# A change to a kernel

A Trainium2 kernel in raw Bass. Each change is traced through the code before it is run; then its result is given, and at the end why.

## The inputs

From the reference program:

~~~python
kernel_name = 'mk_decoder_preln_d2_seqx_r8_7fb845'
~~~

The reference program's inputs, by name, type and shape:

~~~text
x: float32 [64, 64, 256]
ctx_2048: float32 [64, 64, 256]
L0_attn_mu_r: float32 [256]
L0_attn_mu_k: float32 [256]
L0_attn_mu_v: float32 [256]
L0_attn_wkv_w: float32 [256]
L0_attn_wkv_u: float32 [256]
L0_attn_Wr: float32 [256, 256]
L0_attn_Wk: float32 [256, 256]
L0_attn_Wv: float32 [256, 256]
L0_attn_Wo: float32 [256, 256]
L0_xattn_w_in: float32 [192, 64]
L0_xattn_b_in: float32 [192]
L0_xattn_w_out: float32 [64, 64]
L0_xattn_b_out: float32 [64]
L0_xattn_w_ct: float32 [64, 64]
L0_xattn_b_ct: float32 [64]
L0_ffn_w_gate_up: float32 [2048, 256]
L0_ffn_w_proj: float32 [256, 1024]
L1_attn_Wq: float32 [256, 256]
L1_attn_bq: float32 [256]
L1_attn_Wk: float32 [256, 256]
L1_attn_bk: float32 [256]
L1_attn_Wv: float32 [256, 256]
L1_attn_bv: float32 [256]
L1_attn_Wo: float32 [256, 256]
L1_attn_bo: float32 [256]
L1_ffn_Wr: float32 [256, 8]
L1_ffn_Wg: float32 [8, 256, 256]
L1_ffn_Wu: float32 [8, 256, 256]
L1_ffn_Wd: float32 [8, 256, 256]
~~~

## The kernel

This version passes the check below. Parts that the changes do not touch are left out, as marked.

~~~python
from contextlib import ExitStack
import numpy as np
import concourse.bass as bass
from concourse import mybir
F32 = mybir.dt.float32
BF16 = mybir.dt.bfloat16
ALU = mybir.AluOpType
ACT = mybir.ActivationFunctionType
AX = mybir.AxisListType
P = 128
SEQS, T, D = 64, 64, 256
PAIRS = SEQS * T // P
NT = D // P
S2 = P // T
HW = 8
HD = T // HW
NH = 16
# ... lines 18 to 21 left out
GROUP = 64
E8 = 8
PARTS_R = 2
REGION = SEQS * T // PARTS_R
BLOCKS = 2 * REGION // P + E8 - 1
EPS_LN = 1e-5
EPS_F32 = float(np.finfo(np.float32).eps)
# ... lines 29 to 34 left out
C_EPS = C_LOWER + E8 * E8
C_MHALF = C_EPS + 1
C_ONE = C_MHALF + 1
C_BEFORE = C_ONE + 1
C_ONES = C_BEFORE + P
C_UPTO = C_ONES + P
# ... lines 41 to 48 stand in the diff
    c[:, C_ID:C_ID + P] = np.eye(P)
    for h in range(8):
        c[row // DH == h, C_H16 + h] = DH ** -0.5
    for mt in range(NT):
        i = mt * P + row[:, None]
        j = mt * BAND + np.arange(WIN)[None, :]
        c[:, C_BAND + mt * WIN:C_BAND + (mt + 1) * WIN] = np.where(abs(i - j) <= BAND, 0.0, -BIG)
    c[:, C_CAUSAL:C_CAUSAL + T] = np.where(np.arange(T)[None, :] <= row[:, None] % T, 0.0, -BIG)
    i, j = np.divmod(np.arange(E8 * E8), E8)
    c[:, C_LOWER:C_LOWER + E8 * E8] = (j < i).astype(np.float32)[None, :]
    c[:, C_EPS] = EPS_LN
    c[:, C_MHALF] = -0.5
    c[:, C_ONE] = 1.0
    c[:, C_BEFORE:C_BEFORE + P] = np.triu(np.ones((P, P)), 1)
    c[:, C_ONES:C_ONES + P] = 1.0
# ... lines 64 to 71 stand in the diff
def wait(eng, sem, value):
    if isinstance(value, int) and value <= 0:
        return
    eng.wait_ge(sem, value)
def over(eng, n, step):
    step(0, 0, True, False)
# ... lines 78 to 83 left out
def by_parity(i, u, each=16):
    return ((i - u) * (each // 2)) + each if not isinstance(i, int) else (i // 2 + 1) * each
def broadcast_row(dram, offset, n):
    return bass.AP(dram.tensor, offset, [[0, P], [1, n]])
def by_tile(to, vector):
    return [(to[:, t:t + 1], vector[t * P:(t + 1) * P].rearrange("(p a) -> p a", a=1)) for t in range(NT)]
class Core:
    def __init__(self, nc, ctx):
# ... lines 92 to 95 left out
        self.c = self.sb("const_sb", [P, C_ALL])
        self.ps = ctx.enter_context(nc.psum_tensor("ps", [P, 8, 512], F32))
# ... lines 98 to 100 left out
    def sb(self, name, shape, dt=F32, ctx=None):
        return (ctx or self.ctx).enter_context(self.nc.sbuf_tensor(name, shape, dt))
    def sem(self, name):
        self.sems.append(self.nc.alloc_semaphore(name=name))
        return self.sems[-1]
# ... lines 106 to 110 left out
def normalise(nc, v, core, out, p, width=1):
# ... lines 112 to 117 left out
class Finish:
    def __init__(self, core, name, ctx):
        self.core = core
# ... lines 121 to 124 left out
        self.made = core.sem(f"{name}_made")
        self.rstd = core.sem(f"{name}_rstd")
    def statistics(self, nc, v, p, u):
        v.wait_ge(self.made, nth(p, 3, 1))
        nc.vector.bn_stats(self.bst[:], self.xnew[u][:]).then_inc(self.made, 1)
        v.wait_ge(self.made, nth(p, 3, 2))
        nc.vector.tensor_scalar(self.core.x[:, p, :], self.xnew[u][:], 1.0, None, ALU.mult)
        nc.vector.bn_aggr(self.agg[:], self.bst[:]).then_inc(self.made, 1)
    def reciprocal_std(self, nc, g, p):
        g.wait_ge(self.made, nth(p, 3, 3))
# ... lines 135 to 141 left out
def begin_loads(core, name, loads):
    landed = core.nc.alloc_semaphore(name=name)
    with core.nc.Block() as block:
        @block.sync
        def _(sp):
            for to, of in loads:
                sp.dma_start(to, of).then_inc(landed, 16)
    return landed, 16 * len(loads)
def load_x(core, x_dram, const_dram, first, others, zeros, tiles):
    nc = core.nc
    parts, each = 4, PAIRS // 4
    with ExitStack() as ctx:
        bst = core.sb("load_bst", [P, PAIRS, 6], ctx=ctx)
        var = core.sb("load_var", [P, PAIRS], ctx=ctx)
        landed = [core.sem(f"load_x{i}") for i in range(parts)]
        consts, cleared = core.sem("load_constants"), core.sem("load_cleared")
# ... lines 158 to 160 left out
        rows = x_dram.rearrange("(n s) t d -> (s t) n d", s=S2)
# ... lines 162 to 164 left out
        with nc.Block() as block:
            @block.sync
            def _(sp):
                sp.dma_start(core.c[:], const_dram).then_inc(consts, 16)
                for to, of in first:
                    sp.dma_start(to, of).then_inc(weights[0], 16)
# ... lines 171 to 180 left out
            def _(a):
                for i in range(parts):
                    a.dma_start(core.x[:, i * each:(i + 1) * each, :],
                                rows[:, i * each:(i + 1) * each, :]).then_inc(landed[i], 16)
                for i in range(1, len(tiles), 2):
                    a.wait_ge(turned, i + 1)
                    to, of = copy_tile(i)
                    nc.scalar.activation(to, of, ACT.Copy).then_inc(copied[1], 1)
            @block.vector
            def _(v):
                for z in zeros:
                    nc.vector.memset(z, 0.0).then_inc(cleared, 1)
                for p in range(PAIRS):
                    if p % each == 0:
                        v.wait_ge(landed[p // each], 16)
# ... lines 196 to 203 left out
            def _(g):
                g.wait_ge(cleared, len(zeros))
                for to, of in others:
                    g.dma_start(to, of).then_inc(weights[1], 16)
# ... lines 208 to 214 left out
def wide_attention(core, name, ctx_dram, w=None):
    nc, c, ps = core.nc, core.c, core.ps
    banded = w is not None
    NHS = S2 * HW
# ... lines 219 to 226 left out
    ROWS = 6
    PARTS = 3
    R_MAX = 96
    MX = HW * NT
    with ExitStack() as ctx:
        def sb(n, shape, dt=F32):
            return core.sb(f"{name}_{n}", shape, dt, ctx=ctx)
        def sem(n):
            return core.sem(f"{name}_{n}")
        def per_buffer(n):
            return [[sem(f"{n}{u}{s}") for s in range(S2)] for u in range(2)]
# ... lines 238 to 240 left out
        parts = sb("parts", [P, 2, PARTS, D], BF16)
        rest = sb("rest", [P, 2, D])
        scratch = [core.nc.dram_tensor(f"{name}_rows{u}", (2, P, ROWS, D), BF16).ap() for u in range(2)]
        qp = [[sb(f"qp{u}{s}", [P, HW, D], BF16) for s in range(S2)] for u in range(2)]
        kp = [[sb(f"kp{u}{s}", [P, HW, D], BF16) for s in range(S2)] for u in range(2)]
        mx = [sb(f"mx{s}", [P, MX]) for s in range(S2)]
# ... lines 247 to 280 left out
        with nc.Block() as block:
            @block.sync
            def _(sp):
                def load_context(p, u):
                    if banded:
                        wait(sp, gated, 2 * (p - 1))
                        to = enc[u][:]
                    else:
                        wait(sp, v_made, p - 1)
                        to = qk[u][:, 1, :]
                    sp.dma_start(to, ctx_dram.rearrange("(n s) t d -> n (s t) d", s=S2)[p]).then_inc(landed[u], 16)
                def store(p, u):
                    sp.wait_ge(left_over, 2 * (p + 1))
                    at = 0
                    for part, n in Q_ROWS:
                        src = parts[:, 0, part, :].rearrange("p (a d) -> p a d", a=1).broadcast_to([P, n, D])
                        sp.dma_start(scratch[u][0, :, at:at + n, :], src).then_inc(stored[u], 16)
                        at += n
                    at = 0
                    for n in K_ROWS:
                        sp.dma_start(scratch[u][1, :, at:at + n, :], parts[:, 1, 0:n, :]).then_inc(stored[u], 16)
                        at += n
                def place(p, u, s):
                    if s == 0:
                        sp.wait_ge(stored[u], by_parity(p, u, 96))
                    else:
                        wait(sp, scores_t, idx(p - 2, HW * (s + 1)))
                    for m, to in enumerate((qp, kp)):
                        for a in range(QUADS // 2):
                            src = scratch[u][m].rearrange("(g h d) r x -> h (d r) g x", g=QUAD, h=QUADS)[s * QUADS // 2 + a]
                            sp.dma_start(to[u][s][0:ROWS * HD, a * QUAD:(a + 1) * QUAD, :], src).then_inc(placed[u][s], 16)
                def place_maxima(p, u, s):
                    sp.wait_ge(max_kept, run(p, s) + 1)
                    for part in range(PARTS):
                        row = qp[u][s][R_MAX + part:R_MAX + part + 1, :, :].rearrange("a h (m n) -> a (h m) n", n=P)
                        sp.dma_start(row, mrow[s][part * MX:(part + 1) * MX, :]).then_inc(rows_in[u][s], 16)
# ... lines 317 to 332 left out
                sp.wait_ge(preset, 1)
                sp.wait_ge(k_preset, 1)
# ... lines 335 to 708 left out
def gated_mlp(core, name, chunks, gate_w, up_w, down_w, router=None, out_dram=None, landed=None):
    nc, c, ps = core.nc, core.c, core.ps
    moe = router is not None
    C = chunks
    BANK_G, BANK_D, BANK_X, BANK_L = 0, 2, 4, 5
    TURN, EVAC, ROUTE = (2, 3, 4) if moe else (0, 0, 2)
    with ExitStack() as ctx:
        def sb(n, shape, dt=F32):
            return core.sb(f"{name}_{n}", shape, dt, ctx=ctx)
        def sem(n):
            return core.sem(f"{name}_{n}")
# ... lines 720 to 726 left out
        if moe:
# ... lines 728 to 734 left out
            logits, routed, route_exp, added = sem("logits"), sem("routed"), sem("route_exp"), sem("added")
            left = [sem(f"out_left{u}") for u in range(2)]
            ROUTED = 12
        else:
            parts = [sb(f"parts{u}", [P, 3, NT, P], BF16) for u in range(2)]
# ... lines 740 to 744 left out
            squared, summed, ms_made, inv_made = sem("squared"), sem("summed"), sem("ms"), sem("inv")
# ... lines 746 to 749 left out
        with nc.Block() as block:
            @block.tensor
            def _(pe):
# ... lines 753 to 758 left out
                def gate_up(p, u, j):
# ... lines 760 to 763 left out
                    rows = [xt[u][:, kt, :] for kt in range(NT)] if moe else [parts[u][:, n, kt, :] for n in range(3) for kt in range(NT)]
# ... lines 765 to 820 left out
            def _(a):
                def keep_x(p, u):
# ... lines 823 to 826 left out
                    to = xt[u if moe else 0]
                    nc.scalar.activation(to[:].rearrange("p a b -> p (a b)"), ps[:, BANK_X, 0:NT * P], ACT.Copy).then_inc(x_ready, 1)
                def middle_part(p, u):
                    a.wait_ge(left_over, 2 * p + 1)
                    nc.scalar.activation(parts[u][:, 1, :, :], rest[:], ACT.Copy).then_inc(rounded, 1)
# ... lines 832 to 857 left out
            def _(v):
# ... lines 859 to 868 left out
                def first_rest(p, u):
                    v.wait_ge(x_ready, p + 1)
                    wait(v, left_over, 2 * p)
                    nc.vector.tensor_tensor(rest[:], xt[0][:], parts[u][:, 0, :, :], ALU.subtract).then_inc(left_over, 1)
                def last_part(p, u):
                    v.wait_ge(rounded, p + 1)
                    nc.vector.tensor_tensor(parts[u][:, 2, :, :], rest[:], parts[u][:, 1, :, :], ALU.subtract).then_inc(left_over, 1)
                def add_expert(p, u, j):
                    v.wait_ge(downed, idx(p, j) + 1)
                    if j == 0:
                        v.wait_ge(routed, nth(p, ROUTED, ROUTED))
                        wait(v, left[u], by_parity(p - 2, u) if not isinstance(p, int) or p >= 2 else 0)
                        old = core.x[:, p, :]
                    else:
                        v.wait_ge(added, idx(p, j))
                        old = acc[u][:]
                    nc.vector.scalar_tensor_tensor(out=acc[u][:], in0=ps[:, BANK_D + j % 2, 0:D], scalar=wt[u][:, j:j + 1],
                                                   in1=old, op0=ALU.mult, op1=ALU.add).then_inc(added, 1)
# ... lines 887 to 911 left out
                def mean_square(p):
                    v.wait_ge(summed, p + 1)
                    nc.vector.tensor_scalar(ms[:], ps[:, BANK_L, 0:1], 1.0 / FF, 4 * EPS_F32, ALU.mult, ALU.add).then_inc(ms_made, 1)
                def new_x(p, u):
                    v.wait_ge(inv_made, p + 1)
                    v.wait_ge(downed, idx(p, C))
                    nc.vector.scalar_tensor_tensor(out=fin.xnew[u][:], in0=ps[:, BANK_D + u, 0:D], scalar=inv[:],
                                                   in1=core.x[:, p, :], op0=ALU.mult, op1=ALU.add).then_inc(fin.made, 1)
# ... lines 920 to 964 left out
            if moe:
                @block.sync
                def _(sp):
                    def step(p, u, first, last):
                        sp.wait_ge(added, idx(p, C))
                        sp.dma_start(out_dram.rearrange("(n s) t d -> n (s t) d", s=S2)[p], acc[u][:]).then_inc(left[u], 16)
                    over(sp, PAIRS, step)
                    for u in range(2):
                        sp.wait_ge(left[u], 16 * (PAIRS // 2))
            else:
                @block.gpsimd
                def _(g):
                    def step(p, u, first, last):
                        for j in range(C):
# ... lines 979 to 982 left out
                            if j == 0:
                                wait(g, summed, p)
# ... lines 985 to 995 left out
WIDE = 1024
TERNARY_SETS = 2 * FF // P * D // WIDE + NT * FF // WIDE
def load_ternary(core, ctx, w_gu, w_proj):
    nat = core.sb("tern_rows", [P, TERNARY_SETS, WIDE], ctx=ctx)
    loads, gu_sets = [], TERNARY_SETS - NT
    for i in range(TERNARY_SETS):
        if i < gu_sets:
            rows = WIDE // D
            src = w_gu.rearrange("(r p) d -> p r d", p=P)[:, i * rows:(i + 1) * rows, :]
# ... lines 1005 to 1008 left out
def ternary_weights(core, ctx, nat, landed):
    nc, ps = core.nc, core.ps
# ... lines 1011 to 1015 left out
    with ExitStack() as stage:
        sb = lambda n, shape, dt=F32: core.sb(f"tern_{n}", shape, dt, ctx=stage)
        half = sb("half", [P, sets, wide], BF16)
        quant = sb("quant", [P, sets, wide], BF16)
        total, thr, nthr = (sb(n, [P, wide // GROUP]) for n in ("total", "thr", "nthr"))
# ... lines 1021 to 1025 left out
        halved, steps, added, turned, copied, id_made = (
            core.sem(f"tern_{n}") for n in ("halved", "steps", "added", "turned", "copied", "ident"))
        tiles = []
        for r in range(gu_rows):
            for kt in range(NT):
                at = r * D + kt * P
                tiles.append((gu_t[:, kt, r * P:(r + 1) * P], at // wide, at % wide))
# ... lines 1033 to 1038 left out
        with nc.Block() as block:
            @block.vector
            def _(v):
                nc.vector.tensor_copy(ident[:], core.ident).then_inc(id_made, 1)
                for i in range(sets):
                    done = lambda k: v.wait_ge(steps, nth(i, PER, k))
                    v.wait_ge(halved, i + 1)
                    nc.vector.tensor_reduce(total[:], groups(half[:, i, :]), AX.X, ALU.add, apply_absolute_value=True).then_inc(steps, 1)
                    done(1)
                    nc.vector.tensor_scalar(scale[:], total[:], 1.0 / GROUP, floor, ALU.mult, ALU.max).then_inc(steps, 1)
# ... lines 1049 to 1057 left out
                    wait(v, added, 2 * (i - 1))
                    nc.vector.tensor_tensor(groups(wh[i % 2][:]), groups(q[:]), spread(scale[:]), ALU.mult).then_inc(steps, 1)
            @block.gpsimd
            def _(g):
                for i in range(sets):
                    g.wait_ge(steps, nth(i, PER, PER))
                    wait(g, added, 2 * i)
                    nc.gpsimd.tensor_tensor(diff[:], wh[i % 2][:], half[:, i, :], ALU.subtract).then_inc(added, 1)
                    g.wait_ge(added, 2 * i + 1)
                    nc.gpsimd.tensor_tensor(quant[:, i, :], half[:, i, :], diff[:], ALU.add).then_inc(added, 1)
            @block.tensor
            def _(pe):
                pe.wait_ge(id_made, 1)
                for n, (_, i, at) in enumerate(tiles):
                    pe.wait_ge(added, 2 * (i + 1))
                    wait(pe, copied, n - 7)
                    nc.tensor.transpose(ps[:, n % 8, 0:P // 2].bitcast(BF16), quant[:, i, at:at + P], ident[:]).then_inc(turned, 1)
# ... lines 1075 to 1090 left out
            loads.append((gu[:, t, :, m * D:(m + 1) * D], of[:, t * P:(t + 1) * P, :].rearrange("e k f -> k e f")))
        loads.append((down[:, t, :, :], wd[:, t * P:(t + 1) * P, :].rearrange("e k f -> k e f")))
    return (router, gu, down), loads
ROWS = BLOCKS * P
ROW = D + 2
CLEAR = 13
# ... lines 1097 to 1131 stand in the diff
    TURNED = {i + 1: [PP + i] for i in range(PP)}
    LOGITS = {i + 2: [PP + i] for i in range(PP)}
    FULL = {(k + 1) * G + 1: PER + k for k in range(PER)}
    EXPS = {n + 1: g for n, g in FULL.items()}
    RANKS = {n + 2: g for n, g in FULL.items()}
    PLACES = {n + 3: g for n, g in FULL.items()}
# ... lines 1138 to 1143 stand in the diff
        def sem(n):
            return core.sem(f"{name}_{n}")
        row = [sb(f"row{k}", [P, PAIRS, ROW]) for k in range(2)]
        xt = [sb(f"xt{u}", [P, NT, P]) for u in range(2)]
        z, ex, prob, rank, chosen, wts, t1, t2 = (
            sb(n, [P, G, E8]) for n in ("z", "ex", "prob", "rank", "chosen", "wts", "t1", "t2"))
        sel, first, second = (sb(n, [P, GROUPS, G, E8]) for n in ("sel", "first", "second"))
        s1, s2 = (sb(n, [P, PP, E8]) for n in ("s1", "s2"))
        start = [sb(f"start{k}", [P, PP]) for k in range(2)]
# ... lines 1153 to 1155 left out
        at = [sb(f"at{k}", [P, PAIRS], I32) for k in range(2)]
        tokens, over_start, n_blocks, upto, ends = (
            sb("tokens", [P, E8]), sb("over_start", [P, E8, REGION // P]), sb("n_blocks", [P, E8]),
            sb("upto", [P, E8, E8]), sb("ends", [P, E8]))
        begin = sb("begin", [P, E8])
        past, expert_f, expert_c = sb("past", [P, BLOCKS, E8]), sb("expert_f", [P, BLOCKS]), sb("expert_c", [P, BLOCKS])
        expert = [sb(f"expert{h}", [P, BLOCKS], I32) for h in range(PARTS_R)]
        xb = [sb(f"xb{r}", [P, ROW]) for r in range(RB)]
        to = [sb(f"to{r}", [P, 1], I32) for r in range(RB)]
        xbt = [sb(f"xbt{u}", [P, NT, P]) for u in range(2)]
        th = [sb(f"tanh{u}", [P, D]) for u in range(2)]
# ... lines 1167 to 1173 stand in the diff
        counted, tabled = sem("counted"), sem("tabled")
        scattered = [sem(f"scattered{h}") for h in range(PARTS_R)]
# ... lines 1176 to 1185 stand in the diff
                order.append(("block", n + 3))
            order += [("pair", p) for p in TURNED.get(n, [])]
        turn = {what: k for k, what in enumerate(order)}
        kept_before = {}
        for k, (what, i) in enumerate(order):
            kept_before[k] = (sum(w == "pair" for w, _ in order[:k]), sum(w == "block" for w, _ in order[:k]))
# ... lines 1192 to 1196 left out
                else:
                    pe.wait_ge(xb_kept, blocks)
        with nc.Block() as block:
            @block.sync
            def _(sp):
                def load_block(n):
# ... lines 1203 to 1226 stand in the diff
                    k = turn["pair", p]
                    pe.wait_ge(normed, p + 1)
                    bank_free(pe, k)
                    for kt in range(NT):
                        mm = nc.tensor.transpose(ps[:, BANK_X + k % 2, kt * P:(kt + 1) * P], row[0][:, p, kt * P:(kt + 1) * P], core.ident)
# ... lines 1232 to 1255 left out
                def count(part):
                    last = (part + 1) * PER - 1
                    pe.wait_ge(routed, ROUTED * (last + 1))
                    n = 0
                    for q in range(part * PER, last + 1):
                        for i in range(G):
                            n += 1
                            mm = nc.tensor.matmul(ps[:, BANK_P, 0:E8], c[:, C_ONES:C_ONES + P], sel[:, q, i, :], start=(n == 1), stop=(n == PP))
                    mm.then_inc(counted, 1)
                def turn_block(n):
                    k = turn["block", n]
                    pe.wait_ge(xb_in[n % RB], 16 * (n // RB + 1))
                    bank_free(pe, k)
                    for kt in range(NT):
                        mm = nc.tensor.transpose(ps[:, BANK_X + k % 2, kt * P:(kt + 1) * P], xb[n % RB][:, kt * P:(kt + 1) * P], core.ident)
                    mm.then_inc(turned, 1)
                def gate_up(n):
# ... lines 1273 to 1275 left out
                    for kt in range(NT):
                        mm = nc.tensor.matmul(ps[:, BANK_G + n % 2, :], xbt[n % 2][:, kt, :], gu[:, kt, bass.ds(e, 1), :].rearrange("p a f -> p (a f)"),
# ... lines 1278 to 1286 left out
                def down_product(n, e):
                    pe.wait_ge(h_kept, n + 1)
                    wait(pe, y_kept, n)
                    for ft in range(NT):
                        mm = nc.tensor.matmul(ps[:, BANK_D, 0:D], ht[n % 2][:, ft, :], down[:, ft, bass.ds(e, 1), :].rearrange("p a f -> p (a f)"),
                                              start=(ft == 0), stop=(ft == NT - 1))
                    mm.then_inc(downed, 1)
                def expert_of(n):
                    part, b = of(n)
                    if b == 0:
                        pe.wait_ge(tabled, TABLE * part + 9)
                    return pe.value_load(expert[part][0:1, b:b + 1], min_val=0, max_val=E8 - 1)
                turn_x(0)
                pe.wait_ge(*landed)
                for p in range(PP):
                    if p + 1 < PP:
# ... lines 1303 to 1328 left out
            def _(a):
                def copy_row(p):
                    a.wait_ge(normed, p + 1)
                    nc.scalar.activation(row[1][:, p, 0:D], row[0][:, p, 0:D], ACT.Copy).then_inc(copied, 1)
# ... lines 1333 to 1353 left out
                for p in range(PP):
# ... lines 1355 to 1374 left out
            def _(v):
                tt = nc.vector.tensor_tensor
                wide = lambda t: t[:].rearrange("p (i a) -> p i a", a=1).broadcast_to([P, G, E8])
                rows = lambda bank: ps[:, bank, 0:G * E8].rearrange("p (i e) -> p i e", e=E8)
                table8 = lambda at_: c[:, at_:at_ + E8 * E8].rearrange("p (i j) -> p i j", i=E8)
                def normalise_x(p):
                    normalise(nc, v, core, row[0][:, p, 0:D], p).then_inc(normed, 1)
                def less_maximum(g):
                    did = lambda k: v.wait_ge(routed, ROUTED * g + k)
                    v.wait_ge(logits, G * (g + 1))
                    nc.vector.tensor_reduce(lmax[:], rows(BANK_L), AX.X, ALU.max).then_inc(routed, 1)
                    did(1)
                    tt(z[:], rows(BANK_L), wide(lmax), ALU.subtract).then_inc(routed, 1)
                def ranks(g):
# ... lines 1389 to 1394 left out
                    tt(prob[:], ex[:], wide(rsum), ALU.mult).then_inc(routed, 1)
# ... lines 1396 to 1399 left out
                    tt(beats[:], of_j, of_i, ALU.is_gt).then_inc(routed, 1)
                    tt(ties[:], of_j, of_i, ALU.is_equal).then_inc(routed, 1)
                    did(7)
                    tt(ties[:], ties[:], lower, ALU.mult).then_inc(routed, 1)
                    did(8)
                    tt(beats[:], beats[:], ties[:], ALU.add).then_inc(routed, 1)
# ... lines 1406 to 1411 left out
                    tt(chosen[:], prob[:], sel[:, g, :, :], ALU.mult).then_inc(routed, 1)
                def choices(g):
# ... lines 1414 to 1419 left out
                    tt(second[:, g, :, :], sel[:, g, :, :], first[:, g, :, :], ALU.subtract).then_inc(routed, 1)
                    did(15)
                    tt(wts[:], chosen[:], wide(rcsum), ALU.mult).then_inc(routed, 1)
                    did(17)
                    tt(t1[:], wts[:], first[:, g, :, :], ALU.mult).then_inc(routed, 1)
                    tt(t2[:], wts[:], second[:, g, :, :], ALU.mult).then_inc(routed, 1)
                    did(18)
                    nc.vector.tensor_reduce(row[0][:, mine, D + 1], t1[:], AX.X, ALU.add).then_inc(routed, 1)
                    did(19)
                    nc.vector.tensor_reduce(row[1][:, mine, D + 1], t2[:], AX.X, ALU.add).then_inc(routed, 1)
                    v.wait_ge(placed, g + 1)
                    did(20)
                    tt(t1[:], rows(BANK_P), first[:, g, :, :], ALU.mult).then_inc(routed, 1)
                    did(21)
                    tt(t2[:], rows(BANK_P), second[:, g, :, :], ALU.mult).then_inc(routed, 1)
# ... lines 1435 to 1438 left out
                def block_table(part):
                    did = lambda k: v.wait_ge(tabled, TABLE * part + k)
                    starts = c[:, C_STARTS:C_STARTS + REGION // P].rearrange("p (a i) -> p a i", a=1).broadcast_to([P, E8, REGION // P])
                    number = c[:, C_BLOCK:C_BLOCK + BLOCKS]
                    of_part = lambda t: t[:, part * PER:(part + 1) * PER, :, :].rearrange("p q i e -> p (q i) e")
                    mine = slice(part * PP, (part + 1) * PP)
                    v.wait_ge(counted, part + 1)
                    nc.vector.tensor_copy(tokens[:], ps[:, BANK_P, 0:E8]).then_inc(tabled, 1)
                    did(1)
                    tt(over_start[:], tokens[:].rearrange("p (e a) -> p e a", a=1).broadcast_to([P, E8, REGION // P]), starts, ALU.is_gt).then_inc(tabled, 1)
# ... lines 1449 to 1451 left out
                    tt(upto[:], table8(C_UPTO), n_blocks[:].rearrange("p (a e) -> p a e", a=1).broadcast_to([P, E8, E8]), ALU.mult).then_inc(tabled, 1)
# ... lines 1453 to 1455 left out
                    tt(past[:], number.rearrange("p (b a) -> p b a", a=1).broadcast_to([P, BLOCKS, E8]),
                       ends[:].rearrange("p (a e) -> p a e", a=1).broadcast_to([P, BLOCKS, E8]), ALU.is_ge).then_inc(tabled, 1)
# ... lines 1458 to 1462 left out
                    nc.vector.tensor_copy(expert[part][:], expert_c[:]).then_inc(tabled, 1)
                    tt(begin[:], ends[:], n_blocks[:], ALU.subtract).then_inc(tabled, 1)
                    did(10)
                    by_pair = begin[:].rearrange("p (a e) -> p a e", a=1).broadcast_to([P, PP, E8])
                    tt(s1[:], of_part(first), by_pair, ALU.mult).then_inc(tabled, 1)
                    tt(s2[:], of_part(second), by_pair, ALU.mult).then_inc(tabled, 1)
# ... lines 1469 to 1477 left out
                    nc.vector.tensor_copy(at[0][:, mine], start[0][:]).then_inc(tabled, 1)
                    did(16)
                    nc.vector.tensor_copy(at[1][:, mine], start[1][:]).then_inc(tabled, 1)
                def make_hidden(n):
                    v.wait_ge(tanhed, n + 1)
                    wait(v, h_turned, n - 1)
                    nc.vector.scalar_tensor_tensor(out=tg[n % 2][:], in0=th[n % 2][:], scalar=1.0, in1=ps[:, BANK_G + n % 2, 0:D],
                                                   op0=ALU.add, op1=ALU.mult).then_inc(hidden, 1)
                    v.wait_ge(hidden, 2 * n + 1)
# ... lines 1487 to 1497 stand in the diff
                for g in range(PER):
                    less_maximum(g)
                    ranks(g)
                    choices(g)
                block_table(0)
                make_hidden(0)
                for n in range(N):
# ... lines 1505 to 1510 left out
                    if n in EXPS:
                        less_maximum(EXPS[n])
                    if n in RANKS:
                        ranks(RANKS[n])
                    if n in CHOICES:
# ... lines 1516 to 1522 stand in the diff
                    g.wait_ge(copied, p + 1)
# ... lines 1524 to 1547 stand in the diff
                        for p in range(PP + 2 * (n - MOVED), PP + 2 * (n - MOVED) + 2):
                            scatter(p)
def time_mixing(core, name, weights, mu, decay, bonus):
    nc, ps = core.nc, core.ps
    wr, wk, wv, wo = weights
    UNITS = PAIRS // 2
    Q = 2 * S2
# ... lines 1555 to 1557 left out
    BANK_X, BANK_R, BANK_K, BANK_V, BANK_O = 0, 1, 2, 3, 4
# ... lines 1559 to 1563 left out
    with ExitStack() as ctx:
        def sb(n, shape, dt=F32):
            return core.sb(f"{name}_{n}", shape, dt, ctx=ctx)
        def sem(n):
            return core.sem(f"{name}_{n}")
# ... lines 1569 to 1587 left out
        out_mm, made, rstd = sem("out_mm"), sem("made"), sem("rstd")
        now = lambda t: t[:, :, 1:L]
        before = lambda t: t[:, :, 0:T]
        flat = lambda t: t[:].rearrange("p r l -> p (r l)")
        rows = lambda bank: ps[:, bank, :].rearrange("p (r t) -> p r t", t=T)
        def there(q):
            return not (isinstance(q, int) and q >= UNITS)
        with nc.Block() as block:
            @block.tensor
            def _(pe):
# ... lines 1598 to 1615 left out
                def output(q, u):
                    pe.wait_ge(sums, nth(q, SUMS, 8))
                    wait(pe, made, nth(q - 1, 4, 1))
# ... lines 1619 to 1634 left out
            def _(a):
                def keep_x(q, u):
                    a.wait_ge(x_turned, q + 1)
                    nc.scalar.activation(now(xt[u]), rows(BANK_X), ACT.Copy).then_inc(x_ready, 1)
                def keep_products(q, u):
                    a.wait_ge(projected, q + 1)
                    wait(a, diffs, nth(q - 2, DIFFS, 4))
                    nc.scalar.activation(now(kp[u]), rows(BANK_K), ACT.Copy).then_inc(kept, 1)
                    wait(a, share, nth(q - 2, SHARE, 1))
                    nc.scalar.activation(vk[u][:], rows(BANK_V), ACT.Copy).then_inc(kept, 1)
                    wait(a, sums, nth(q - 2, SUMS, 6))
                    nc.scalar.activation(er[u][:], rows(BANK_R), ACT.Exp, scale=-1.0).then_inc(kept, 1)
# ... lines 1647 to 1678 left out
            def _(v):
                def tt(out, x0, x1, op):
                    return nc.vector.tensor_tensor(out, x0, x1, op)
                def mix(q, u):
                    v.wait_ge(x_ready, q + 1)
                    tt(dx[:], now(xt[u]), before(xt[u]), ALU.subtract).then_inc(mixed, 1)
# ... lines 1685 to 1703 left out
                def recurrence(q, u):
# ... lines 1705 to 1707 left out
                    tt(now(ev), now(e2b), vk[u][:], ALU.mult).then_inc(sums, 1)
# ... lines 1709 to 1714 left out
                    tt(n1[:], e1[:], before(aa), ALU.mult).then_inc(sums, 1)
                    did(4)
                    v.wait_ge(share, nth(q, SHARE, 1))
                    tt(num[:], n1[:], n2[:], ALU.add).then_inc(sums, 1)
                def ratio(q, u):
# ... lines 1720 to 1726 left out
                    tt(y[u][:], flat(num), flat(rd), ALU.mult).then_inc(sums, 1)
                def new_x(q, u):
                    did = lambda k: v.wait_ge(made, nth(q, 4, k))
                    v.wait_ge(out_mm, q + 1)
                    tt(xnew[u][:], ps[:, BANK_O, :].rearrange("p (w d) -> p w d", w=2), core.x[:, bass.ds(2 * q, 2), :], ALU.add).then_inc(made, 1)
# ... lines 1732 to 1734 left out
                    ins.then_inc(made, 1)
# ... lines 1736 to 1739 left out
                    ins.then_inc(made, 1)
                def keep(q):
                    v.wait_ge(rstd, nth(q, 2, 2))
                    nc.vector.tensor_scalar(core.stat[:, bass.ds(2 * q, 2), 0:1], agg[:, :, 0:1], 1.0, None, ALU.mult)
                    nc.vector.tensor_scalar(core.stat[:, bass.ds(2 * q, 2), 1:2], rs[:, :, 1:2], 1.0, None, ALU.mult).then_inc(made, 1)
# ... lines 1745 to 1783 left out
            def _(g):
                def tt(out, x0, x1, op):
                    return nc.gpsimd.tensor_tensor(out, x0, x1, op)
                def differences(q, u):
                    g.wait_ge(maxima, 2 * q + 1)
                    wait(g, exps, nth(q - 1, EXPS, 1))
                    tt(a1[:], before(top), now(top), ALU.subtract).then_inc(diffs, 1)
                    wait(g, exps, nth(q - 1, EXPS, 2))
                    tt(a2[:], now(kp[u]), now(top), ALU.subtract).then_inc(diffs, 1)
                    g.wait_ge(maxima, 2 * q + 2)
                    wait(g, exps, nth(q - 1, EXPS, 3))
                    tt(b1[:], before(top), pm[:], ALU.subtract).then_inc(diffs, 1)
                    wait(g, exps, nth(q - 1, EXPS, 4))
                    tt(b2[:], now(kp[u]), pm[:], ALU.subtract).then_inc(diffs, 1)
                def pool_share(q, u):
                    g.wait_ge(exps, nth(q, EXPS, 4))
                    wait(g, sums, nth(q - 1, SUMS, 5))
                    tt(n2[:], e2[:], vk[u][:], ALU.mult).then_inc(share, 1)
                    g.wait_ge(sums, nth(q, SUMS, 3))
                    tt(d1[:], e1[:], before(bb), ALU.mult).then_inc(share, 1)
                    g.wait_ge(share, nth(q, SHARE, 2))
                    tt(den[:], d1[:], e2[:], ALU.add).then_inc(share, 1)
                def reciprocal_std(q):
                    g.wait_ge(made, nth(q, 4, 3))
# ... lines 1808 to 1819 left out
def causal_attention(core, name, weights, b_q, b_k, b_v, b_o):
    nc, c, ps = core.nc, core.c, core.ps
# ... lines 1822 to 1824 left out
    BANK_X, BANK_QK, BANK_V, BANK_S, BANK_T, BANK_O = 0, 1, 2, 3, 5, 7
    SM = 5
    with ExitStack() as ctx:
        def sb(n, shape, dt=F32):
            return core.sb(f"{name}_{n}", shape, dt, ctx=ctx)
        def sem(n):
            return core.sem(f"{name}_{n}")
# ... lines 1832 to 1839 left out
        top, total, rtotal = (sb(n, [P, NH]) for n in ("top", "total", "rtotal"))
# ... lines 1841 to 2073 left out
def decoder(nc, i, out):
    with ExitStack() as ctx:
        core = Core(nc, ctx)
# ... lines 2077 to 2091 left out
        with ExitStack() as stage:
            regions, cleared = clear_regions(core, stage)
# ... lines 2094 to 2096 left out
        with ExitStack() as own:
            rows, loads = load_ternary(core, own, i['L0_ffn_w_gate_up'], i['L0_ffn_w_proj'])
# ... lines 2099 to 2125 left out
~~~

## The check

Each version is built for the chip and then run in the instruction-level simulator with its race detector on. The run must end, and the outputs must be finite and agree with the reference within bounds. A version can fail by a data race, a semaphore race, a deadlock, NaN or inf, wrong values, a read of memory that it has not written, or a refusal by the build. The simulator fills memory that was never written with NaN and refuses most reads of bytes that still belong to an earlier tile.

## Change 1, to the kernel above

~~~diff
--- before.py
+++ after.py
@@ -41,8 +41,8 @@
 C_STARTS = C_UPTO + 64
 C_BLOCK = C_STARTS + REGION // P
 C_SPARE = C_BLOCK + BLOCKS
-C_TOKEN = C_SPARE + 13
-C_ALL = C_TOKEN + PAIRS // PARTS_R
+C_TOKEN = C_SPARE + BLOCKS
+C_ALL = C_TOKEN + 2 * (PAIRS // PARTS_R)
 def constant_table():
     c = np.zeros((P, C_ALL), np.float32)
     row = np.arange(P)
@@ -64,8 +64,11 @@
     c[:, C_UPTO:C_UPTO + E8 * E8] = (j <= i).astype(np.float32)[None, :]
     c[:, C_STARTS:C_STARTS + REGION // P] = np.arange(REGION // P) * P
     c[:, C_BLOCK:C_BLOCK + BLOCKS] = np.arange(BLOCKS)
-    c[:, C_SPARE:C_SPARE + CLEAR] = REGION + (row[:, None] * CLEAR + np.arange(CLEAR)[None, :]) % P
-    c[:, C_TOKEN:C_TOKEN + PAIRS // PARTS_R] = row[:, None] + P * np.arange(PAIRS // PARTS_R)[None, :]
+    q, a = np.divmod(np.arange(BLOCKS), CLEAR)
+    c[:, C_SPARE:C_SPARE + BLOCKS] = 2 * REGION + (q * P + row[:, None]) * CLEAR + a
+    pp = PAIRS // PARTS_R
+    for k in range(2):
+        c[:, C_TOKEN + k * pp:C_TOKEN + (k + 1) * pp] = k * REGION + row[:, None] * pp + np.arange(pp)[None, :]
     return c
 def nth(run, per, k):
     return run * per + k
@@ -1097,35 +1100,38 @@
 def clear_regions(core, ctx):
     nc = core.nc
     x_in = [nc.dram_tensor(f"moe_rows_in{h}", (ROWS, ROW), F32).ap() for h in range(PARTS_R)]
-    total = [nc.dram_tensor(f"moe_total{h}", (REGION + P, D), F32).ap() for h in range(PARTS_R)]
+    y_out = [nc.dram_tensor(f"moe_rows_out{h}", (2 * REGION + ROWS, D), F32).ap() for h in range(PARTS_R)]
     zero = core.sb("region_zero", [P, CLEAR, ROW], ctx=ctx)
     made, cleared = nc.alloc_semaphore(name="region_zero_made"), nc.alloc_semaphore(name="region_cleared")
+    parts = ROWS // (P * CLEAR)
     with nc.Block() as block:
         @block.gpsimd
         def _(g):
             nc.gpsimd.memset(zero[:].rearrange("p a d -> p (a d)"), 0.0).then_inc(made, 1)
             g.wait_ge(made, 1)
-            nc.gpsimd.tensor_copy(zero[:, :, D:D + 1], core.c[:, C_SPARE:C_SPARE + CLEAR].rearrange("p (a b) -> p a b", b=1)).then_inc(made, 1)
+            for q in range(parts):
+                wait(g, cleared, 16 * PARTS_R * q)
+                spare = core.c[:, C_SPARE + q * CLEAR:C_SPARE + (q + 1) * CLEAR]
+                nc.gpsimd.tensor_copy(zero[:, :, D:D + 1], spare.rearrange("p (a b) -> p a b", b=1)).then_inc(made, 1)
         @block.sync
         def _(sp):
-            sp.wait_ge(made, 2)
-            for h in range(PARTS_R):
-                for at in range(0, ROWS, P * CLEAR):
-                    to = x_in[h][at:at + P * CLEAR, :].rearrange("(p a) d -> p a d", a=CLEAR)
+            for q in range(parts):
+                sp.wait_ge(made, q + 2)
+                for h in range(PARTS_R):
+                    to = x_in[h][q * P * CLEAR:(q + 1) * P * CLEAR, :].rearrange("(p a) d -> p a d", a=CLEAR)
                     sp.dma_start(to, zero[:]).then_inc(cleared, 16)
-                sp.dma_start(total[h][REGION:REGION + P, :], zero[:, 0, 0:D]).then_inc(cleared, 16)
-    return (x_in, total), (cleared, 16 * PARTS_R * (ROWS // (P * CLEAR) + 1))
+    return (x_in, y_out), (cleared, 16 * PARTS_R * parts)
 def routed_experts(core, name, experts, regions, out_dram, landed):
     nc, c, ps = core.nc, core.c, core.ps
     router, gu, down = experts
-    x_in, total = regions
+    x_in, y_out = regions
     PP = PAIRS // PARTS_R
     G = 8
     GROUPS = PAIRS // G
     PER = PP // G
     N = PARTS_R * BLOCKS
     BANK_G, BANK_X, BANK_H, BANK_D, BANK_L, BANK_P = 0, 2, 4, 5, 6, 7
-    RB = 6
+    RB = 5
     ROUTED, TABLE = 25, 18
     I32 = mybir.dt.int32
     NORMED = {i: [PP + i] for i in range(PP)}
@@ -1138,6 +1144,9 @@
     CHOICES = {n + 4: g for n, g in FULL.items()}
     COUNT = max(CHOICES) + 1
     MOVED = COUNT + 2
+    QUARTERS = 4
+    EACH = PP // QUARTERS
+    SUMMED = {BLOCKS + 8 + 2 * i: i for i in range(PP)}
     with ExitStack() as ctx:
         def sb(n, shape, dt=F32):
             return core.sb(f"{name}_{n}", shape, dt, ctx=ctx)
@@ -1167,7 +1176,7 @@
         tg = [sb(f"tg{u}", [P, D]) for u in range(2)]
         h = [sb(f"h{u}", [P, D]) for u in range(2)]
         ht = [sb(f"ht{u}", [P, NT, P]) for u in range(2)]
-        yb = [sb(f"yb{r}", [P, D]) for r in range(4)]
+        yb = [sb(f"yb{r}", [P, D]) for r in range(RB)]
         numbered, normed, copied, x_kept, logits = (sem(n) for n in ("numbered", "normed", "copied", "x_kept", "logits"))
         turned, xb_kept = sem("turned"), sem("xb_kept")
         routed, route_exp, placed = sem("routed"), sem("route_exp"), sem("placed")
@@ -1176,10 +1185,13 @@
         xb_in = [sem(f"xb_in{r}") for r in range(RB)]
         gu_made, tanhed, hidden = (sem(n) for n in ("gate_up", "tanh", "hidden"))
         h_turned, h_kept, downed, y_kept = (sem(n) for n in ("h_turned", "h_kept", "down", "y_kept"))
-        begun = [sem(f"total_begun{h}") for h in range(PARTS_R)]
-        to_made, added, left = sem("to_made"), sem("added"), sem("out_left")
+        sent = [sem(f"y_sent{r}") for r in range(RB)]
+        y_in = [[sem(f"y_in{h}_{q}") for q in range(QUARTERS)] for h in range(PARTS_R)]
+        to_made, summed, left = sem("to_made"), sem("summed"), sem("out_left")
         def of(n):
             return divmod(n, BLOCKS)
+        def uses(n, r):
+            return (n - r + RB - 1) // RB
         order = [("pair", p) for p in range(PP)] + [("block", n) for n in range(3)]
         for n in range(N):
             if n + 3 < N:
@@ -1203,24 +1215,30 @@
                     part, b = of(n)
                     if b == 0:
                         sp.wait_ge(scattered[part], 2 * 16 * PP)
-                    wait(sp, added, 16 * (n - RB + 1))
+                    wait(sp, sent[n % RB], 16 * (n // RB))
                     sp.dma_start(xb[n % RB][:], x_in[part][b * P:(b + 1) * P, :]).then_inc(xb_in[n % RB], 16)
-                def store_out(part):
-                    sp.wait_ge(added, 16 * BLOCKS * (part + 1))
-                    rows = out_dram.rearrange("n t d -> (n t) d")
-                    for q in range(4):
-                        each = REGION // 4
-                        sp.dma_start(rows[part * REGION + q * each:part * REGION + (q + 1) * each, :].rearrange("(a b) d -> a (b d)", b=4),
-                                     total[part][q * each:(q + 1) * each, :].rearrange("(a b) d -> a (b d)", b=4)).then_inc(left, 16)
-                for part in range(PARTS_R):
-                    sp.dma_start(total[part][0:REGION, :].rearrange("(n q) d -> q n d", q=P),
-                                 core.x[:, part * PP:(part + 1) * PP, :]).then_inc(begun[part], 16)
+                def load_outputs(part):
+                    for r in range(RB):
+                        sp.wait_ge(sent[r], 16 * uses((part + 1) * BLOCKS, r))
+                    for q in range(QUARTERS):
+                        for k in range(2):
+                            of_plane = y_out[part][k * REGION:(k + 1) * REGION, :].rearrange("(p i) d -> p i d", p=P)
+                            sp.dma_start(row[k][:, part * PP + q * EACH:part * PP + (q + 1) * EACH, 0:D],
+                                         of_plane[:, q * EACH:(q + 1) * EACH, :]).then_inc(y_in[part][q], 16)
+                def store_out(part, q):
+                    at = part * PP + q * EACH
+                    sp.wait_ge(summed, 2 * (at + EACH))
+                    sp.dma_start(out_dram.rearrange("(n s) t d -> (s t) n d", s=S2)[:, at:at + EACH, :], core.x[:, at:at + EACH, :]).then_inc(left, 16)
                 for n in range(N):
                     load_block(n)
-                    if n == BLOCKS + RB:
-                        store_out(0)
-                store_out(1)
-                sp.wait_ge(left, 16 * 4 * PARTS_R)
+                    if n == BLOCKS + 5:
+                        load_outputs(0)
+                    if n - 3 in SUMMED and SUMMED[n - 3] % EACH == EACH - 1:
+                        store_out(0, SUMMED[n - 3] // EACH)
+                load_outputs(1)
+                for q in range(QUARTERS):
+                    store_out(1, q)
+                sp.wait_ge(left, 16 * QUARTERS * PARTS_R)
             @block.tensor
             def _(pe):
                 def turn_x(p):
@@ -1487,11 +1505,18 @@
                     tt(h[n % 2][:], tg[n % 2][:], ps[:, BANK_G + n % 2, D:2 * D], ALU.mult).then_inc(hidden, 1)
                 def keep_y(n):
                     v.wait_ge(downed, n + 1)
-                    wait(v, added, 16 * (n - 3))
-                    nc.vector.tensor_scalar(yb[n % 4][:], ps[:, BANK_D, 0:D], xb[n % RB][:, D + 1:D + 2], None, ALU.mult).then_inc(y_kept, 1)
-                ids = c[:, C_TOKEN:C_TOKEN + PP].rearrange("p (n a) -> p n a", a=1)
+                    wait(v, sent[n % RB], 16 * (n // RB))
+                    nc.vector.tensor_scalar(yb[n % RB][:], ps[:, BANK_D, 0:D], xb[n % RB][:, D + 1:D + 2], None, ALU.mult).then_inc(y_kept, 1)
+                def add_up(p):
+                    part, i = divmod(p, PP)
+                    if i % EACH == 0:
+                        v.wait_ge(y_in[part][i // EACH], 32)
+                    tt(core.x[:, p, :], core.x[:, p, :], row[0][:, p, 0:D], ALU.add).then_inc(summed, 1)
+                    v.wait_ge(summed, 2 * p + 1)
+                    tt(core.x[:, p, :], core.x[:, p, :], row[1][:, p, 0:D], ALU.add).then_inc(summed, 1)
                 for part in range(PARTS_R):
                     for k in range(2):
+                        ids = c[:, C_TOKEN + k * PP:C_TOKEN + (k + 1) * PP].rearrange("p (n a) -> p n a", a=1)
                         nc.vector.tensor_copy(row[k][:, part * PP:(part + 1) * PP, D:D + 1], ids).then_inc(numbered, 1)
                 for p in range(PP):
                     normalise_x(p)
@@ -1516,7 +1541,11 @@
                         choices(CHOICES[n])
                     if n == COUNT + 1:
                         block_table(1)
+                    if n in SUMMED:
+                        add_up(SUMMED[n])
                 keep_y(N - 1)
+                for p in range(PP, PAIRS):
+                    add_up(p)
             @block.gpsimd
             def _(g):
                 def scatter(p):
@@ -1524,24 +1553,21 @@
                     for k in range(2):
                         g.indirect_dma_start(x_in[p // PP], bass.IndirectOffsetOnAxis(ap=at[k][:, p:p + 1], axis=0), row[k][:, p, :], None,
                                              ).then_inc(scattered[p // PP], 16)
-                def add(n):
+                def send(n):
                     part, b = of(n)
                     g.wait_ge(xb_in[n % RB], 16 * (n // RB + 1))
-                    wait(g, added, 16 * (n - RB + 1))
+                    wait(g, sent[n % RB], 16 * (n // RB))
                     nc.gpsimd.tensor_copy(to[n % RB][:], xb[n % RB][:, D:D + 1]).then_inc(to_made, 1)
-                    if b == 0:
-                        g.wait_ge(begun[part], 16)
                     g.wait_ge(to_made, n + 1)
                     g.wait_ge(y_kept, n + 1)
-                    wait(g, added, 16 * n)
-                    g.indirect_dma_start(total[part], bass.IndirectOffsetOnAxis(ap=to[n % RB][:, 0:1], axis=0), yb[n % 4][:], None,
-                                         compute_op=ALU.add).then_inc(added, 16)
+                    g.indirect_dma_start(y_out[part], bass.IndirectOffsetOnAxis(ap=to[n % RB][:, 0:1], axis=0), yb[n % RB][:], None,
+                                         ).then_inc(sent[n % RB], 16)
                 g.wait_ge(numbered, 2 * PARTS_R)
                 g.wait_ge(tabled, TABLE)
                 for p in range(PP):
                     scatter(p)
                 for n in range(N):
-                    add(n)
+                    send(n)
                     if n == MOVED:
                         g.wait_ge(tabled, 2 * TABLE)
                     if MOVED <= n < MOVED + PP // 2:
~~~

### Trace

1. The diff, in order.
   - Constants: `C_SPARE` widens from 13 to BLOCKS columns, and `C_TOKEN` from 16 to 32.
   - `constant_table`: spare ids become distinct rows past 2*REGION; token ids become k*REGION + row*pp + i.
   - `clear_regions`: DRAM `total` is replaced by `y_out`; the spare ids are copied in three rounds through `zero`, with `made` and `cleared`.
   - `routed_experts` head: RB goes from 6 to 5; `QUARTERS`, `EACH`, `SUMMED` are new; `yb` goes from 4 to RB buffers.
   - Semaphores: `begun` and `added` go; `sent`, `y_in`, `summed` and the helper `uses` come.
   - SP: `load_block` waits on `sent`; `load_outputs` is new; `store_out` takes (part, q).
   - Vector: `keep_y` uses `sent`; `add_up` is new; `ids` depends on k.
   - GpSimd: `add` becomes `send`, a plain indirect write.

2. Numbers. REGION = 64*64/2 = 2048. BLOCKS = 4096//128 + 7 = 39. ROWS = 39*128 = 4992. PAIRS = 32, PP = 16, EACH = 4, N = 2*39 = 78.

3. Constants. Is every target row in `y_out` in bounds and unique? Spare ids run from 4096 to 4096 + 383*13 + 12 = 9087; `y_out` has 4096 + 4992 = 9088 rows. Token ids run from 0 to 2047 for k = 0 and 2048 to 4095 for k = 1. The read view `"(p i) d -> p i d", p=P` has i = 16, so row p*16 + i goes to partition p, pair i, the same map as `row[:, None] * pp + np.arange(pp)`. Both parts reuse the ids within their own `y_out`. In bounds and unique, so the removal of the serial accumulate loses nothing: the skill's duplicate-index warning for scatters does not apply.

4. `clear_regions`. parts = 4992/(128*13) = 3. GpSimd trip q=0 writes ids after `made` >= 1 and raises it to 2. SP waits `q + 2` = 2 and issues two loads-out, `cleared` reaching 32. Trip q=1 waits `16 * PARTS_R * q` = 32, when exactly two DMAs have been issued, so 32 means both have landed. Trip q=2 waits 64; `made` reaches 4; SP waits 4. The return value is 16*2*3 = 96. No overwrite under a DMA in flight; columns other than D stay zero from the memset. The waits that consume this count are in omitted lines.

5. Is unwritten DRAM read in `y_out`, which is never cleared? Only rows 0 to 4095 are read, and each token's two choices write one row in each plane. Those come from scattered rows whose column D holds the ids. Spare rows are written and never read. Closed by the wait in `load_outputs` on all five `sent`, tested next.

6. Slot counts. `uses(39, r)` = (39 - r + 4)//5: r=0 gives 8 (blocks 0 to 35), r=3 gives 8 (3 to 38), r=4 gives 7 (4 to 34). Sum 8+8+8+8+7 = 39. `uses(78, r)`: 16, 16, 16, 15, 15, sum 78. Can two sends in one slot fill one count together? `send(n)` first waits `sent[n % RB], 16 * (n // RB)`, so one is in flight per slot; the Trainium skill, in its DMA page, asks for exactly one semaphore per in-flight slot. Sound.

7. Reuse of `xb`, `yb`, `to`. `load_block(5)` waits `sent[0]` >= 16, meaning block 0's scatter finished; that followed `y_kept` and `to_made`, and `y_kept` followed the down product, which needs the transposed block. All readers of the slot are ended. `keep_y(5)` waits the same count before writing `yb[0]`. Closed.

8. Does `load_outputs` overwrite `row` while scatters still read it? SP passed `sp.wait_ge(scattered[part], 2 * 16 * PP)` = 512 at b == 0 of that part, which is all 32 scatters. The transposes and row copies precede routing and hence the scatters. Only columns 0:D are written. `add_up` waits `y_in` >= 32, which is both planes' DMAs. The second add waits `summed` >= 2p+1 before reading the first's result. Operands are SBUF fp32, with one column range each. Nothing open here.

9. Can the mid-loop waits on SP block the pipeline? `load_outputs(0)` comes after load 44 and needs sends up to 38; load 44 itself already needed send 39. `add_up(0)` is at n = 39+8 = 47 on Vector, and needs SP only up to n = 44. The first store needs `summed` >= 8, from `add_up(3)` at Vector n = 53, while SP has already issued load 56. The transposes' look-ahead in `order` is n+3 = 56. The PE loop is partly omitted; the printed order shows no cycle.

10. Trips of the store condition: `if n - 3 in SUMMED and SUMMED[n - 3] % EACH == EACH - 1`. `SUMMED` has keys 47 + 2i for i = 0 to 15, so 47 to 77.
    - i = 3: key 53, fires at n = 56, `store_out(0, 0)`.
    - i = 7: key 61, fires at n = 64, `store_out(0, 1)`.
    - i = 11: key 69, fires at n = 72, `store_out(0, 2)`.
    - i = 15: key 77, would fire at n = 80.
   The loop is `for n in range(N)`, ending at n = 77. So does any other line issue `store_out(0, 3)`? After the loop stand `load_outputs(1)` and `for q in range(QUARTERS): store_out(1, q)`, all for part 1. No printed line does.

11. The final wait: `sp.wait_ge(left, 16 * QUARTERS * PARTS_R)` = 16*4*2 = 128. Increments of `left` come only from `store_out`: three for part 0 and four for part 1, that is 7*16 = 112. The count stays at 112, and SP waits for ever. Pairs 12 to 15 of the output are also never stored, but the wait precedes any comparison.

12. Space. `yb` adds 1024 bytes per partition, `xb` gives back 1032, the constants add 42*4 = 168: small growth. Semaphores grow by 5+8+1-2-1-1 = 10; the total cannot be formed from the printed lines.

13. Weighing. The ids, slot counts and row reuse hold. The missing quarter is fixed by Python loop bounds, independent of schedule, and SP's last wait is 16 short. The forecast is a hang at the end of the routed-expert block; the missing output would only be a later symptom.

Verdict before the run: it deadlocks (chance of passing: 3 in 100).

### Result

The version deadlocked.

~~~text
DeadlockException: Deadlock detected!
simulate(): machine quiescent with 5 timeline(s) still parked — deadlock:
  The program has branches, so an instruction said to be still to come may never run.
  Core 0: SP is stuck at I-18074 (UnconditionalBranch, just after kernel.py:1231): moe_out_left (Sem145) is 112 and must be >= 128. Everything found on this core that adds to it has run; SP I-11186 (DMACopy, kernel.py:1231) is the last in program order.
  Core 0: PE is stuck at I-18082 (EventSemaphore, just after kernel.py:1309): barrier_Pool_Activation_PE_DVE_SP_release (Sem97) is 0 and must be >= 1. PL I-18089 (EventSemaphore) would add 4, but comes 1 instruction after I-18088, where PL is stuck.
  Core 0: PL is stuck at I-18088 (EventSemaphore, just after kernel.py:1563): barrier_Pool_Activation_PE_DVE_SP_gather (Sem96) is 3 and must be >= 4. SP I-18085 (Drain, just after kernel.py:1231) would add 1, but comes 1 instruction after I-18074, where SP is stuck.
  Core 0: ACT is stuck at I-18080 (EventSemaphore, just after kernel.py:1371): barrier_Pool_Activation_PE_DVE_SP_release (Sem97) is 0 and must be >= 1. PL I-18089 (EventSemaphore) would add 4, but comes 1 instruction after I-18088, where PL is stuck.
  Core 0: DVE is stuck at I-18084 (EventSemaphore, just after kernel.py:1516): barrier_Pool_Activation_PE_DVE_SP_release (Sem97) is 0 and must be >= 1. PL I-18089 (EventSemaphore) would add 4, but comes 1 instruction after I-18088, where PL is stuck.
~~~

## Trying a fix

Steps 10 and 11 found this. The message's `moe_out_left` is `left`, 112 against 128 on SP, with every increment found already run. The key 77 of `SUMMED` needs trip 80. The repair must supply `store_out(0, 3)`, here after the loop or by earlier keys inside it, not a smaller final wait.

~~~diff
--- before.py
+++ after.py
@@ -1236,4 +1236,5 @@
                     if n - 3 in SUMMED and SUMMED[n - 3] % EACH == EACH - 1:
                         store_out(0, SUMMED[n - 3] // EACH)
+                store_out(0, QUARTERS - 1)
                 load_outputs(1)
                 for q in range(QUARTERS):
~~~

The added call waits for `summed` >= 32, which `add_up(15)` supplies at Vector trip 77. That trip needs no later SP work, since load 77 and `load_outputs(0)` are already issued. Seven stores become eight, so `left` reaches 128 and pairs 12 to 15 are written. No buffer or semaphore is added. The remaining risk is a wrong value or a race that the deadlock hid, possibly in a left-out line. Chance of passing: 90 in 100.

The patched version passed the check.

The run confirms that the missing quarter was the only fault the check finds; the patched version was not run on a chip. The patch cures it and gives up no overlap: `load_outputs(1)` waits for the last send, which follows `keep_y(N - 1)`, and Vector comes to that only after `add_up(15)`. By the printed lines the call could also stand after `load_outputs(1)`, or the keys of `SUMMED` could start three trips earlier, so that the last one fires at trip 77; neither was run.

## Why change 1 failed

The rule comes from the code: SP's last wait counts DMAs that only `store_out` issues, so every part and quarter it counts needs a call that runs. Before the change, `store_out(0)` stood at `n == BLOCKS + RB`, inside the loop, and `store_out(1)` after it, and each call issued all four of its DMAs.

A chip would hang too, since no instruction supplies the missing 16.

The trace in hindsight. The verdict before the run was right. Steps 10 and 11 decided it. The result settles the doubt left in step 9: SP got past its mid-loop waits, and PE, ACT and DVE finished their work and stood at the closing barrier. The part of step 8 about row copies and transposes ending before routing, and the part of step 5 about each token's two choices filling both planes, rested on lines left out; the patched version keeps both arrangements and passes.

To carry over. When work is scheduled inside a Python-unrolled loop through a table of keys plus an offset, check that the last key plus the offset is below the loop's end, or that code after the loop issues what falls past it, and count the issued DMAs against the final wait.
